# A change to a kernel

A Trainium2 kernel in raw Bass. Each change is traced through the code before it is run; then its result is given, and at the end why.

## The inputs

From the reference program:

~~~python
kernel_name = 'mk_adaln_d4_jaxref_r8_b19b7d'
~~~

The reference program's inputs, by name, type and shape:

~~~text
L0_attn_x: float32 [2, 1024, 128]
L0_attn_Wq: float32 [128, 128]
L0_attn_Wk: float32 [128, 128]
L0_attn_Wv: float32 [128, 128]
L0_attn_Wo: float32 [128, 128]
L0_attn_delta: float32 [128]
L0_attn_G1: float32 [128, 64]
L0_attn_G2: float32 [64, 128]
L0_attn_norm_w: float32 [128]
L0_ffn_w1_w: float32 [512, 128]
L0_ffn_w1_s: float32 [512]
L0_ffn_w2_w: float32 [512, 128]
L0_ffn_w2_s: float32 [512]
L0_ffn_h1_w: float32 [512, 512]
L0_ffn_h1_s: float32 [512]
L0_ffn_h2_w: float32 [512, 512]
L0_ffn_h2_s: float32 [512]
L0_ffn_w3_w: float32 [128, 512]
L0_ffn_w3_s: float32 [128]
L0_c: float32 [2, 128]
L0_wmod: float32 [128, 768]
L1_attn_Wq: float32 [128, 128]
L1_attn_Wk: float32 [128, 128]
L1_attn_Wv: float32 [128, 256]
L1_attn_Wg: float32 [128, 256]
L1_attn_gk_w1: float32 [128, 16]
L1_attn_gk_w2: float32 [16, 128]
L1_attn_gk_b2: float32 [128]
L1_attn_g_norm_w: float32 [64]
L1_attn_Wo: float32 [256, 128]
L1_ffn_W1: float32 [128, 512]
L1_ffn_b1: float32 [512]
L1_ffn_A1: float32 [3, 128, 8]
L1_ffn_B1: float32 [3, 8, 512]
L1_ffn_R1: float32 [128, 3]
L1_ffn_W2: float32 [512, 128]
L1_ffn_b2: float32 [128]
L1_ffn_A2: float32 [3, 512, 8]
L1_ffn_B2: float32 [3, 8, 128]
L1_ffn_R2: float32 [512, 3]
L1_c: float32 [2, 128]
L1_wmod: float32 [128, 768]
L2_attn_W_in: float32 [512, 128]
L2_attn_conv_w: float32 [256, 1, 4]
L2_attn_conv_b: float32 [256]
L2_attn_A_log: float32 [256, 16]
L2_attn_D: float32 [256]
L2_attn_W_out: float32 [128, 256]
L2_ffn_w1_w: float32 [512, 128]
L2_ffn_w1_s: float32 [512]
L2_ffn_w2_w: float32 [512, 128]
L2_ffn_w2_s: float32 [512]
L2_ffn_h1_w: float32 [512, 512]
L2_ffn_h1_s: float32 [512]
L2_ffn_h2_w: float32 [512, 512]
L2_ffn_h2_s: float32 [512]
L2_ffn_w3_w: float32 [128, 512]
L2_ffn_w3_s: float32 [128]
L2_c: float32 [2, 128]
L2_wmod: float32 [128, 768]
L3_attn_W_query: float32 [16, 128, 8]
L3_attn_W_key: float32 [16, 128, 8]
L3_attn_W_val: float32 [16, 128, 8]
L3_attn_W_out: float32 [16, 8, 128]
L3_ffn_Wqkv: float32 [6, 128, 3072]
L3_ffn_q_scale: float32 [6, 64]
L3_ffn_k_scale: float32 [6, 64]
L3_ffn_Wo: float32 [6, 1024, 128]
L3_ffn_ln_g: float32 [6, 128]
L3_ffn_ln_b: float32 [6, 128]
L3_ffn_W1: float32 [6, 128, 682]
L3_ffn_b1: float32 [6, 682]
L3_ffn_W2: float32 [6, 341, 128]
L3_ffn_b2: float32 [6, 128]
L3_c: float32 [2, 128]
L3_wmod: float32 [128, 768]
~~~

## The kernel

This version passes the check below. Parts that the changes do not touch are left out, as marked.

~~~python
from contextlib import ExitStack
import numpy as np
import concourse.bass as bass
from concourse import mybir
F32 = mybir.dt.float32
BF16 = mybir.dt.bfloat16
ALU = mybir.AluOpType
ACT = mybir.ActivationFunctionType
AX = mybir.AxisListType.X
P = 128
BATCH = 2
SEQ = 1024
TOK = BATCH * SEQ
TILES = TOK // P
BT = SEQ // P
BLK = 512
# ... lines 17 to 20 left out
DEPTH = 6
# ... lines 22 to 42 left out
    return sum(n for _, n in PACKS[pack])
def view(tensor, pack, name, rows=P):
    at = 0
# ... lines 46 to 53 left out
    def __init__(self, arena, at=0):
        self.arena, self.at = arena, at
    def take(self, n):
        got = self.arena[:, self.at:self.at + n]
        self.at += n
        assert self.at <= ARENA, self.at
        return got
# ... lines 61 to 92 left out
    nc.vector.tensor_copy(m.scwide[:, :, :], spread(m.sc[:, :], P)).then_inc(s["wide"], 1)
# ... lines 94 to 108 left out
    at = (l * 4 + 2 * sub + which) * 2 + b
    return m.modc[:, at:at + 1]
def gate_row(m, l, sub, b):
    at = (sub * 2 + b) * P
# ... lines 113 to 129 left out
        here = slice(4 * g, 4 * g + 4)
# ... lines 131 to 133 left out
        nc.gpsimd.tensor_tensor(m.rstd[:, here], m.rstd[:, here], m.nhalf[:, 0:4], ALU.pow).then_inc(s["rstd"], 1)
# ... lines 135 to 148 left out
def add_gated(nc, dve, m, ps, t0, n, row, tmp):
    nc.vector.tensor_tensor(tmp, ps, row, ALU.mult)
    dve.drain()
    return nc.vector.tensor_tensor(m.x[:, t0:t0 + n, :], m.x[:, t0:t0 + n, :], tmp, ALU.add)
# ... lines 153 to 167 left out
    at = (FINE + 1) * BLOCK
# ... lines 169 to 172 left out
    T = nc.tensor
# ... lines 174 to 179 left out
        bank = m.ps[:, n % 8, :]
# ... lines 181 to 199 left out
    def scores(n, pair):
        quarter, c = divmod(n, CHUNKS)
        cols = slice(c * P, (c + 1) * P)
        job = n * pairs + pair
        if job >= 3:
            pe.wait_ge(s["picked"], job - 2)
        for lev in range(LEVELS + 1):
            if c == 0 and pair == 0 and lev < LEVELS:
                pe.wait_ge(s["level"], quarter * LEVELS + lev + 1)
            for e in range(2):
                h = 2 * pair + e
                rows = slice(h * g.dk, (h + 1) * g.dk)
                if lev < LEVELS:
                    left = right = g.lev[rows, quarter % 2, lev, cols]
                else:
                    left, right = g.kT[rows, n * P:(n + 1) * P], g.qT[rows, n * P:(n + 1) * P]
                bank = 2 * (job % 3) + e
                for key, query, size, at in level_blocks(lev):
                    last = T.matmul(m.ps[key:key + size, bank, at:at + size], left[:, key:key + size],
                                    right[:, query:query + size], start=True, stop=True)
        last.then_inc(s["scored"], 1)
# ... lines 221 to 275 left out
    A = nc.scalar.activation
# ... lines 277 to 279 left out
        bank = m.ps[:, n % 8, :]
# ... lines 281 to 328 left out
    V = nc.vector
# ... lines 330 to 340 left out
    def halves(x, lev):
        return x.rearrange("p (a e b) -> p a e b", e=2, b=1 << lev)
    def differences(quarter, which):
        here = slice(quarter * SPAN4, (quarter + 1) * SPAN4)
# ... lines 345 to 362 left out
        here = slice(quarter * SPAN4, (quarter + 1) * SPAN4)
# ... lines 364 to 453 left out
    g.heads, g.dk, g.dv = (2, 64, 64) if layer == 0 else (4, 32, 64)
# ... lines 455 to 470 left out
    g.gate = a.take(TILES * g.vd).rearrange("p (a b) -> p a b", b=g.vd)
# ... lines 472 to 474 left out
    g.at = a.take(2 * g.heads * P).rearrange("p (a h b) -> p a h b", a=2, h=g.heads)
# ... lines 476 to 487 left out
    late = Carver(m.arena, a.at)
# ... lines 489 to 492 left out
    T = nc.tensor
# ... lines 494 to 567 left out
    f.w1, f.w2 = v("w1"), v("w2")
# ... lines 569 to 589 left out
    T = nc.tensor
    pe.wait_ge(m.loaded["mole"], 16)
    for t in range(TILES):
        last = T.matmul(m.ps[:, 0, t * 32:t * 32 + 27], m.hT[:, t * P:(t + 1) * P], f.ar1, start=True, stop=True)
# ... lines 594 to 611 left out
    for bank in range(6):
# ... lines 613 to 627 left out
    for bank in range(6):
# ... lines 629 to 652 left out
    V = nc.vector
# ... lines 654 to 687 left out
    for bank in range(6):
# ... lines 689 to 691 left out
        wide = m.ps[:, bank, 0:n * WIDE2].rearrange("p (a b) -> p a b", b=WIDE2)
# ... lines 693 to 698 left out
    f.w1, f.ar1, f.b1, f.b2 = v("w1"), v("ar1"), v("b1"), v("b2")
    f.w2 = v("w2").rearrange("p (a b) -> p a b", a=HB)
# ... lines 701 to 711 left out
    T = nc.tensor
# ... lines 713 to 738 left out
    A = nc.scalar.activation
# ... lines 740 to 768 left out
    V = nc.vector
# ... lines 770 to 817 left out
    f.res, f.xc, f.dt, f.bx, f.decay, f.h = (two(TOK) for _ in range(6))
# ... lines 819 to 822 left out
HEADS, KD = 16, 8
# ... lines 824 to 843 left out
def mha_tensor(nc, pe, m, s, f):
    T = nc.tensor
    pe.wait_ge(m.loaded["l3"], 16)
    for n, (kind, b, half) in enumerate(HEAD_JOBS):
# ... lines 848 to 862 left out
        bank = (par + j) % 2
# ... lines 864 to 881 left out
        for half in range(2):
# ... lines 883 to 885 left out
    def values(r, par, kt):
        n = RING * r + par
        pe.wait_ge(s["exped"], n * BT + kt + 1)
        if kt == 0:
            pe.wait_ge(s["vcopied"], n + 1)
            if not isinstance(n, int) or n >= 2:
                pe.wait_ge(s["o_read"], n - 1)
        for g in range(4):
            last = T.matmul(m.ps[32 * g:32 * g + 32, 6 + par % 2, 0:QUARTER], f.vst[par][:, kt, :],
                            f.prob[:, kt, g * QUARTER:(g + 1) * QUARTER], start=kt == 0, stop=kt == BT - 1,
                            skip_group_check=True)
        if kt == BT - 1:
            last.then_inc(s["pv"], 1)
# ... lines 899 to 906 left out
        before = pair_at(r, par, -1)
# ... lines 908 to 939 left out
def mha_scalar(nc, act, m, s, f):
    A = nc.scalar.activation
# ... lines 942 to 944 left out
        at = 6 * b
# ... lines 946 to 952 left out
        for half in range(2):
# ... lines 954 to 969 left out
    def step(r, par, first, last):
        n = RING * r + par
        for kt in range(BT):
            act.wait_ge(s["st_made"], n * BT + kt + 1)
            slot = 2 + 2 * (kt % 2)
            A(f.prob[:, kt, :].rearrange("p (a b) -> p a b", a=2), m.ps[:, slot:slot + 2, :], ACT.Exp,
              scale=float(KD) ** -0.5).then_inc(s["exped"], 1)
# ... lines 977 to 986 left out
def mha_vector(nc, dve, m, s, f):
    V = nc.vector
# ... lines 989 to 1008 left out
    def maxima(r, par):
        n = RING * r + par
        dve.drain()
        mp = f.mp[:, :].rearrange("p (a b) -> p a b", b=2)
        V.tensor_tensor(f.mcol[:, :], mp[:, :, 0], mp[:, :, 1], ALU.max).then_inc(s["maxima"], 1)
        dve.wait_ge(s["s_made"], n * S_JOBS + S_JOBS)
        if not isinstance(n, int) or n >= 1:
            dve.wait_ge(s["mparts"], n)
        V.tensor_scalar(f.mneg[:, :], m.ps[0:BT, par % 2, 0:P], -1.0, None, ALU.mult).then_inc(s["s_read"], 1)
        dve.drain().then_inc(s["mneg"], 1)
# ... lines 1019 to 1043 left out
def mha_gpsimd(nc, pool, m, s, f):
# ... lines 1045 to 1059 left out
    def split(r, par):
        G = nc.gpsimd
# ... lines 1062 to 1082 left out
def mha_sync(nc, sp, m, s, f):
    def regroup(b):
        rows = slice(b * HEADS, (b + 1) * HEADS)
        for part, (made, before) in enumerate((("rounded", 0), ("rounded", 2), ("subtracted", 2))):
# ... lines 1087 to 1102 left out
    def maxima(r, par):
        n = RING * r + par
        sp.wait_ge(s["mparts"], n + 1)
        sp.dma_start(f.scr_m[par].rearrange("s (q t) -> q s t", q=BT), f.mparts[:, :, :]).then_inc(s["mstored"], 16)
        sp.wait_ge(s["mstored"], 16 * n + 16)
        sp.dma_start(f.qst[par][MAX_AT:MAX_AT + 3, :], f.scr_m[par]).then_inc(s["mrow"][par % 2], 16)
# ... lines 1109 to 1121 left out
    sp.wait_ge(s["grouped"], 2 * 8 * 16)
# ... lines 1123 to 1126 left out
def mha_setup(m):
# ... lines 1128 to 1149 left out
    late = Carver(m.arena, a.at)
    f.recip = [late.take(P) for _ in range(BATCH)]
# ... lines 1152 to 1155 left out
DH = 64
LH = 16
INNER = LH * DH
QB = INNER // P
WIN = 32
HALF = P // 2
SPAN = WIN + HALF
KEYS = WIN + P
FRONT = WIN + 1
# ... lines 1165 to 1167 left out
GUARD = 1e-24
FF = 341
# ... lines 1170 to 1184 stand in the diff
    def project(t, at, j, rows):
        w = f.w[deep_at(t)[2] % 2]
        for half in range(2):
            last = T.matmul(m.ps[0:rows.stop - rows.start, at + half, :], f.xs[t % 2][:, rows],
                            w.wqkv[:, j * INNER + half * BLK:j * INNER + (half + 1) * BLK], start=True, stop=True)
        return last
    def queries(t):
        if t % (BATCH * BT) == 0:
            rnd = deep_at(t)[2]
            pe.wait_ge(s["weights"][rnd % 2], 16 * (rnd // 2 + 1))
# ... lines 1195 to 1202 stand in the diff
        return last
    def scores(t, j):
        c = deep_at(t)[1]
        for bank in (4, 5):
            T.matmul(m.ps[:, bank, 0:GROUP * SPAN], f.identb,
                     f.bands[:, c:c + 1, :].broadcast_to([P, GROUP, SPAN]), start=True, stop=False,
                     skip_group_check=True)
        for i in range(GROUP):
            for half in range(2):
                for e in range(2):
                    h = ORDER[GROUP * (j + e) + i]
                    rows = slice(DH * e, DH * e + DH)
                    last = T.matmul(m.ps[HALF * half:HALF * (half + 1), 4 + e, i * SPAN:(i + 1) * SPAN],
                                    f.qT[rows, h // 2, HALF * half:HALF * (half + 1)],
                                    f.kT[t % 2][rows, h // 2, HALF * half:HALF * half + SPAN], start=False, stop=True,
                                    skip_group_check=True)
                    if i == GROUP - 1 and half == 1:
                        last.then_inc(s["scored"], 1)
# ... lines 1221 to 1225 left out
    def heads(t):
# ... lines 1227 to 1234 left out
        last.then_inc(s["heads"], 1)
    def outputs(t):
        w = f.w[deep_at(t)[2] % 2]
# ... lines 1238 to 1319 stand in the diff
        turn(f.rot[t % 2], 0, 6).then_inc(s["qk_turned"], 1)
    def start():
# ... lines 1322 to 1340 stand in the diff
        scores(t, 0)
        if behind:
            pe.wait_ge(s["p_copied"], 2 * t - 1)
            pe.wait_ge(s["normed"], 2 * t)
            probs(1)
# ... lines 1346 to 1445 stand in the diff
    def wide(at, rows=P):
        return m.ps[0:rows, at:at + 2, :]
    def halves(ap):
        return ap.rearrange("p (a b) -> p a b", a=2)
    def square_queries(t):
# ... lines 1451 to 1467 stand in the diff
        act.drain().then_inc(s["staged"], 1)
    def norms(t):
        ss = f.ss[t % 2]
        act.wait_ge(s["sumsq"], t + 1)
        A(ss, ss, ACT.Ln, scale=NORM_SHIFT)
        act.drain()
        A(ss, ss, ACT.Exp, scale=-0.5).then_inc(s["rnorm"], 1)
    def turned(t):
        kT = f.kT[t % 2]
        before = repeat(f.xa[:, 0, 0:WIN], QB) if t % BT == 0 else f.kT[1 - t % 2][:, :, P:KEYS]
        A(kT[:, :, 0:WIN], before, ACT.Copy)
        act.wait_ge(s["qk_turned"], 2 * t + 1)
# ... lines 1480 to 1527 stand in the diff
                p = GROUP * j + i
                last = A(f.prob[:, p, :], m.ps[:, 4 + j % 2, i * SPAN:(i + 1) * SPAN], ACT.Exp,
# ... lines 1530 to 1539 stand in the diff
            act.wait_ge(s["p_made"], 2 * t - 1)
        exponentials(0)
        exponentials(1)
# ... lines 1543 to 1581 stand in the diff
    V.tensor_copy(f.identb, m.ident)
    V.tensor_copy(f.bands[:, 0, :], f.band0)
# ... lines 1584 to 1589 left out
    def rotate(t, j, at):
        h, c, rnd, b = deep_at(t)
        half = slice(j * INNER, (j + 1) * INNER)
        raw, tab = wide_heads(at), f.tab[rnd % 2]
# ... lines 1594 to 1596 left out
        for e in range(2):
            here, there = slice(32 * e, 32 * e + 32), slice(32 - 32 * e, 64 - 32 * e)
# ... lines 1599 to 1601 left out
    def rotate_queries(t):
        if t % (BATCH * BT) == 0:
            dve.wait_ge(s["tables"], deep_at(t)[2] + 1)
# ... lines 1605 to 1621 stand in the diff
                      m.ps[0:SPAN, PROB_AT:PROB_AT + 2, :].rearrange("p a (i b) -> p (a i) b", b=P))\
            .then_inc(s["p_copied"], 1)
    def reciprocals(t, j):
        dve.wait_ge(s["exped"], 4 * t + 2 * j + 2)
        here = f.rsum[t % 2][:, 8 * j:8 * j + 8]
        V.reciprocal(here, here).then_inc(s["recip"], 1)
    def copy_heads(t):
        dve.wait_ge(s["heads"], t + 1)
        V.tensor_copy(f.oT, m.ps[:, 6:8, :].rearrange("p a (i b) -> p (a i) b", b=P)).then_inc(s["o_copied"], 1)
    def add_y(t):
        h, c, rnd, b = deep_at(t)
# ... lines 1633 to 1696 stand in the diff
        rotate_queries(1)
# ... lines 1698 to 1706 stand in the diff
                            m.ps[:, 4 + j % 2, 0:GROUP * SPAN].rearrange("p (h k) -> p h k", h=GROUP), AX, ALU.max,
                            negate=True).then_inc(s["maxima"], 1)
        maxima(0)
        maxima(1)
        if behind:
            second_probs(t - 1)
        if ahead2:
# ... lines 1714 to 1769 stand in the diff
    def normalise(t, j):
        pool.wait_ge(s["recip"], 2 * t + j + 1)
        here = f.prob[:, 8 * j:8 * j + 8, :]
        G.tensor_tensor(here, here, spread(f.rsum[t % 2][:, 8 * j:8 * j + 8], SPAN), ALU.mult).then_inc(s["normed"], 1)
    def add_sines(t, j):
        pool.wait_ge(s["products"], 2 * t + j + 1)
        here = slice(j * INNER, (j + 1) * INNER)
        G.tensor_tensor(f.rot[t % 2][:, here], f.rot[t % 2][:, here], f.sin[:, here], ALU.add)
    def scale(t):
# ... lines 1779 to 1781 left out
        G.tensor_tensor(r, r, spread(f.ss[t % 2], DH), ALU.mult).then_inc(s["rotated"], 1)
    def tables(rnd, first):
        w, tab = f.w[rnd % 2], f.tab[rnd % 2]
        scale = w.ks if first else w.qs
        G.tensor_tensor(tab[:, :, first, :], tab[:, :, first, :], repeat(scale, BT), ALU.mult)
# ... lines 1787 to 1810 stand in the diff
        tables(0, 0)
        tables(0, 2)
        pool.drain().then_inc(s["tables"], 1)
        add_sines(1, 0)
# ... lines 1815 to 1825 stand in the diff
        if t + 2 < VISITS:
# ... lines 1827 to 1829 left out
        if b == 1 and rnd + 1 < DEPTH:
            if c == 3:
                pool.wait_ge(s["weights"][(rnd + 1) % 2], 16 * ((rnd + 1) // 2 + 1))
                pool.wait_ge(s["rotary"], 32 if rnd == 0 else 16 * (rnd + 2))
                tables(rnd + 1, 0)
            elif c == 4:
                tables(rnd + 1, 2)
                pool.drain().then_inc(s["tables"], 1)
# ... lines 1838 to 1865 stand in the diff
    f.band, f.band0 = view(m.packs["const"], "const", "band"), view(m.packs["const"], "const", "band0")
# ... lines 1867 to 1872 left out
        w.wqkv, w.w1, w.b1, w.b2, w.qs, w.ks, w.lng, w.lnb = (
            view(buf, "deep", name) for name in ("wqkv", "w1", "b1", "b2", "qs", "ks", "lng", "lnb"))
        w.wo = view(buf, "deep", "wo").rearrange("p (a b) -> p a b", a=QB)
        w.w2 = view(buf, "deep", "w2").rearrange("p (a b) -> p a b", a=3)
        f.w.append(w)
    old = Carver(m.packs["tern"])
    f.xa, f.xb = (old.take(BATCH * (FRONT + SEQ)).rearrange("p (b t) -> p b t", b=BATCH) for _ in range(2))
# ... lines 1880 to 1894 left out
    f.mean, f.centre = a.take(P), a.take(P)
    f.eps, f.spare = a.take(1), a.take(1)
# ... lines 1897 to 1906 stand in the diff
        def sb(name, shape, dt=F32):
# ... lines 1908 to 1912 left out
        m.ps = ctx.enter_context(nc.psum_tensor("ps", [P, 8, BLK], F32))
# ... lines 1914 to 1916 left out
        m.packs = {k: sb("pack_" + k, [P, columns(k)]) for k in ("const", "l0", "tern", "l1", "mole", "l2", "l3")}
# ... lines 1918 to 1920 left out
        m.grow = sb("grow", [P, LAYERS, 4 * P])
        m.stats = sb("stats", [P, TILES, 6])
        m.mv = sb("mv", [P, TILES, 2])
        m.rstd = sb("rstd", [P, TILES])
# ... lines 1925 to 1927 left out
        first = Carver(m.arena)
# ... lines 1929 to 1933 left out
        m.loaded = {k: sem("loaded_" + k) for k in list(m.packs) + ["mod", "x"]}
# ... lines 1935 to 1944 left out
        ffn_s = [tern, sems("mole", MOLE_SEMS), tern, sems("deep", DEEP_SEMS)]
# ... lines 1946 to 1948 left out
        def _(sp):
            sp.dma_start(m.packs["const"][:, :], d["const"]).then_inc(m.loaded["const"], 16)
            sp.dma_start(wmod, d["mod"]).then_inc(m.loaded["mod"], 16)
            sp.dma_start(m.x[:, :, :], d["x"].rearrange("b (t p) f -> p (b t) f", p=P)).then_inc(m.loaded["x"], 16)
            sp.dma_start(m.masks[:, :], d["masks"]).then_inc(m.loaded["x"], 16)
            for k in ("l0", "tern", "l1", "mole", "l2", "l3"):
                sp.dma_start(m.packs[k][:, :], d[k]).then_inc(m.loaded[k], 16)
            sp.wait_ge(m.stage_done, ENGINES * 5)
            sp.dma_start(m.packs["tern"][:, :], d["tern2"]).then_inc(m.loaded["tern"], 16)
            sp.wait_ge(m.stage_done, ENGINES * 14)
# ... lines 1959 to 2024 left out
def pad(a, rows=P):
# ... lines 2026 to 2046 left out
def rotary_tables():
    half = np.arange(0, 64, 2, dtype=np.float32)
# ... lines 2049 to 2053 left out
    scale = np.power(base[None, :], power[:, None]).astype(np.float32)
    scale = np.concatenate([scale, scale], -1)
# ... lines 2056 to 2063 left out
    first = seen & ((j >= 0) | (i >= 64))
    big = np.float32(-1e30)
    return np.where(seen, np.float32(0), big), np.where(first, np.float32(0), big)
def kernel(**inputs):
# ... lines 2068 to 2108 left out
    def halves(b):
        return np.concatenate([col(b[:341]), col(b[341:])], axis=1)
# ... lines 2111 to 2123 left out
~~~

## The check

Each version is built for the chip and then run in the instruction-level simulator with its race detector on. The run must end, and the outputs must be finite and agree with the reference within bounds. A version can fail by a data race, a semaphore race, a deadlock, NaN or inf, wrong values, a read of memory that it has not written, or a refusal by the build. The simulator fills memory that was never written with NaN and refuses most reads of bytes that still belong to an earlier tile. The race detector takes semaphore waits and drains, with what follows from them, as order. Queue order serves between TensorE's matmuls and transposes, except in the row-tile case below; on another engine it does not order a compute instruction's write after an earlier compute instruction's read, whatever the distance. It also counts as data races, when nothing orders them, two engines on one PSUM bank and 32-partition quadrant, reads included; two matmuls from different row tiles of one tiling mode into one bank and quadrant; and two Pool instructions in which different Q7 cores both read or both write the same 16 partitions, the cores being counted from each operand's start partition. A wait on an engine's compute instruction covers its earlier compute instructions. Most reads of SBUF or PSUM bytes last written under another tensor's name are refused, padding included.

## Change 1, to the kernel above

~~~diff
--- before.py
+++ after.py
@@ -1170,15 +1170,18 @@
 FF_ROWS = [P, P, FF - 2 * P]
 HALVES = DEPTH * BATCH
 VISITS = HALVES * BT
+BLOCKS = VISITS // 4
 Q_AT, K_AT = 2, 0
-V0_AT, V1_AT = 2, 2
+V_AT = 2
 PROB_AT = 0
 HEADS_AT = 6
-START_V = (4, 6)
+START_V = 4
 def deep_at(t):
     h, c = divmod(t, BT)
     rnd, b = divmod(h, BATCH)
     return h, c, rnd, b
+def v_moves(t):
+    return sum(2 + (u % BT != 0) for u in range(t % 2, t + 1, 2))
 def deep_tensor(nc, pe, m, s, f):
     T = nc.tensor
     pe.wait_ge(s["ready"], 1)
@@ -1195,8 +1198,8 @@
         project(t, Q_AT, 0, slice(WIN, KEYS)).then_inc(s["qk_made"], 1)
     def keys(t):
         project(t, K_AT, 1, slice(WIN, KEYS)).then_inc(s["qk_made"], 1)
-    def values(t, half, at):
-        project(t, at, 2, slice(HALF * half, HALF * half + SPAN)).then_inc(s["v_made"], 1)
+    def values(t, at):
+        project(t, at, 2, slice(WIN, KEYS)).then_inc(s["v_made"], 1)
     def turn(src, k0, bank):
         for i in range(4):
             last = T.transpose(m.ps[:, bank, i * P:(i + 1) * P], src[:, (k0 + i) * P:(k0 + i + 1) * P], m.ident)
@@ -1238,82 +1241,67 @@
         for k in range(QB):
             last = T.matmul(m.ps[:, 6, 0:P], w.wo[:, k, :], f.oT[:, k, :], start=k == 0, stop=k == QB - 1)
         last.then_inc(s["y"], 1)
-    def centre(e, i, bank):
-        T.matmul(m.ps[:, bank, :], f.centre, f.xc[i], start=True, stop=True).then_inc(s["filled"], 1)
-    def variance(e, i, bank):
-        T.matmul(m.ps[:, bank, :], f.mean, f.dev[i], start=True, stop=True).then_inc(s["filled"], 1)
-    def first(e, i, k, gate, bank):
-        w, rows = f.w[e // BATCH % 2], FF_ROWS[k]
+    def centre(n, bank):
+        T.matmul(m.ps[:, bank, :], f.centre, f.xc[n % 2], start=True, stop=True).then_inc(s["filled"], 1)
+    def variance(n, bank):
+        T.matmul(m.ps[:, bank, :], f.mean, f.dev, start=True, stop=True).then_inc(s["filled"], 1)
+    def first(n, k, gate, bank):
+        w, rows = f.w[n // 4 % 2], FF_ROWS[k]
         at = gate * FF + k * P
-        T.matmul(m.ps[0:rows, bank, :], w.w1[:, at:at + rows], f.xc[i], start=True, stop=True).then_inc(s["filled"], 1)
-    def second(e, i, bank):
-        w = f.w[e // BATCH % 2]
+        T.matmul(m.ps[0:rows, bank, :], w.w1[:, at:at + rows], f.xc[n % 2], start=True, stop=True)\
+            .then_inc(s["filled"], 1)
+    def second(n, bank):
+        w = f.w[n // 4 % 2]
         for k, rows in enumerate(FF_ROWS):
-            last = T.matmul(m.ps[:, bank, :], w.w2[0:rows, k, :], f.gl[3 * i + k][0:rows, :], start=k == 0, stop=k == 2)
+            last = T.matmul(m.ps[:, bank, :], w.w2[0:rows, k, :], f.gl[k][0:rows, :], start=k == 0, stop=k == 2)
         last.then_inc(s["filled"], 1)
-    def ffn_pair(e, c):
-        if c == 1:
-            pe.wait_ge(s["shifted"], 2 * e + 2)
-            centre(e, 0, 7)
-            centre(e, 1, 6)
-        elif c == 2:
-            variance(e, 1, 7)
-            pe.wait_ge(s["hn"], 2 * e + 1)
-            first(e, 0, 0, 1, 6)
-        elif c == 3:
-            first(e, 0, 2, 1, 7)
-            pe.wait_ge(s["hn"], 2 * e + 2)
-            first(e, 1, 0, 1, 6)
-        elif c == 4:
-            first(e, 1, 2, 1, 7)
-            first(e, 0, 0, 0, 6)
-        elif c == 5:
-            first(e, 0, 2, 0, 7)
-            first(e, 1, 0, 0, 6)
-        elif c == 6:
-            first(e, 1, 1, 0, 7)
-            first(e, 1, 2, 0, 6)
-    def ffn_one(e, c):
-        if c == 1:
-            pe.wait_ge(s["c_read"], 4 * e + 4)
-            variance(e, 0, 7)
-        elif c == 2:
-            pe.wait_ge(s["rstd"], 4 * e + 3)
-            first(e, 0, 1, 1, 7)
-            pe.wait_ge(s["g_copied"], 6 * e + 1)
-        elif c == 3:
-            pe.wait_ge(s["g_copied"], 6 * e + 3)
-            first(e, 1, 1, 1, 7)
-            pe.wait_ge(s["g_copied"], 6 * e + 4)
-        elif c == 4:
-            pe.wait_ge(s["g_copied"], 6 * e + 6)
-            first(e, 0, 1, 0, 7)
-            pe.wait_ge(s["glu"], 6 * e + 1)
-        elif c == 5:
-            pe.wait_ge(s["glu"], 6 * e + 3)
-            second(e, 0, 7)
-            pe.wait_ge(s["glu"], 6 * e + 4)
-        elif c == 6:
-            pe.wait_ge(s["glu"], 6 * e + 6)
-            second(e, 1, 7)
-    def ffn_taken(e, c):
-        if c == 1:
-            pe.wait_ge(s["rstd"], 4 * e + 1)
-        elif c == 2:
-            pe.wait_ge(s["g_copied"], 6 * e + 2)
-        elif c == 3:
-            pe.wait_ge(s["g_copied"], 6 * e + 5)
-        elif c == 4:
-            pe.wait_ge(s["glu"], 6 * e + 2)
-        elif c == 5:
-            pe.wait_ge(s["added"], 2 * e + 1)
-        elif c == 6:
-            pe.wait_ge(s["added"], 2 * e + 2)
-    def turn_rotated(t, y_read, e, c):
+    def ffn(t):
+        q, r = divmod(t, 4)
+        if r == 0 and q >= 2:
+            first(q - 2, 1, 1, 2)
+            first(q - 2, 2, 1, 3)
+        elif r == 1 and q >= 1:
+            pe.wait_ge(s["shifted"], q)
+            centre(q - 1, 2)
+            if q >= 2:
+                first(q - 2, 0, 0, 3)
+        elif r == 2 and q >= 1:
+            pe.wait_ge(s["c_read"], 2 * q)
+            variance(q - 1, 2)
+            if q >= 2:
+                first(q - 2, 2, 0, 3)
+        elif r == 3 and q >= 1:
+            if q >= 2:
+                pe.wait_ge(s["glu"], 3 * (q - 2) + 3)
+                second(q - 2, 2)
+            pe.wait_ge(s["hn"], q)
+            first(q - 1, 0, 1, 3)
+    def ffn_third(t):
+        q, r = divmod(t, 4)
+        if r == 1 and q >= 2:
+            pe.wait_ge(s["o_copied"], t)
+            first(q - 2, 1, 0, 7)
+    def ffn_taken(t):
+        q, r = divmod(t, 4)
+        if r == 0 and q >= 2:
+            pe.wait_ge(s["g_copied"], 3 * (q - 2) + 3)
+        elif r == 1 and q >= 1:
+            pe.wait_ge(s["c_read"], 2 * (q - 1) + 1)
+            if q >= 2:
+                pe.wait_ge(s["glu"], 3 * (q - 2) + 1)
+        elif r == 2 and q >= 1:
+            pe.wait_ge(s["rstd"], 2 * (q - 1) + 1)
+            if q >= 2:
+                pe.wait_ge(s["glu"], 3 * (q - 2) + 3)
+        elif r == 3 and q >= 1:
+            if q >= 2:
+                pe.wait_ge(s["added"], q - 1)
+            pe.wait_ge(s["g_copied"], 3 * (q - 1) + 1)
+    def turn_rotated(t, y_read):
         turn(f.rot[t % 2], 8, 4)
         turn(f.rot[t % 2], 12, 5).then_inc(s["qk_turned"], 1)
-        if e >= 0:
-            ffn_taken(e, c)
+        if t % 4 == 2 and t >= 10:
+            pe.wait_ge(s["glu"], 3 * (t // 4 - 2) + 2)
         turn(f.rot[t % 2], 4, 7)
         if y_read:
             pe.wait_ge(s["added_y"], y_read)
@@ -1322,19 +1310,18 @@
         pe.wait_ge(s["staged"], 1)
         queries(0)
         keys(0)
-        values(0, 0, START_V[0])
-        values(0, 1, START_V[1])
+        values(0, START_V)
         pe.wait_ge(s["staged"], 2)
         pe.wait_ge(s["q_squared"], 1)
         queries(1)
-        pe.wait_ge(s["products"], 2)
+        pe.wait_ge(s["k_squared"], 1)
         keys(1)
-        pe.wait_ge(s["v_copied"], 2)
+        pe.wait_ge(s["v_copied"], 1)
         pe.wait_ge(s["rotated"], 1)
-        turn_rotated(0, 0, -1, 0)
+        turn_rotated(0, 0)
     def visit(t):
-        h, c, rnd, b = deep_at(t)
         behind, ahead2, ahead1 = t > 0, t + 2 < VISITS, t + 1 < VISITS
+        gelu = t % 4 == 1 and t > 8
         pe.wait_ge(s["turned"], t + 1)
         if behind:
             pe.wait_ge(s["exped"], 4 * t)
@@ -1346,100 +1333,96 @@
         if ahead2:
             pe.wait_ge(s["staged"], t + 3)
             if behind:
-                pe.wait_ge(s["v_copied"], 2 * t + 2)
+                pe.wait_ge(s["v_copied"], t + 1)
             else:
                 pe.wait_ge(s["q_squared"], t + 2)
             queries(t + 2)
         if behind:
-            pe.wait_ge(s["v_copied"], 2 * t)
+            pe.wait_ge(s["v_spread"][(t - 1) % 2], 16 * v_moves(t - 1))
             pe.wait_ge(s["p_copied"], 2 * t)
             heads(t - 1)
+        if not gelu:
+            pe.wait_ge(s["exped"], 4 * t + 2)
+            scores(t, 2)
         if ahead2:
             if not behind:
-                pe.wait_ge(s["products"], 2 * t + 4)
+                pe.wait_ge(s["k_squared"], t + 2)
             keys(t + 2)
-        if h > 0 and 1 <= c <= 6:
-            pe.wait_ge(s["o_copied"], t)
-            ffn_pair(h - 1, c)
-        pe.wait_ge(s["exped"], 4 * t + 2)
-        scores(t, 2)
-        if ahead1:
-            if ahead2:
-                pe.wait_ge(s["q_squared"], t + 3)
-            else:
-                pe.wait_ge(s["v_copied"], 2 * t + 2)
-            values(t + 1, 0, V0_AT)
+            pe.wait_ge(s["q_squared"], t + 3)
+        else:
+            pe.wait_ge(s["v_copied"], t + 1)
+        ffn(t)
+        if gelu:
+            pe.wait_ge(s["exped"], 4 * t + 2)
+            scores(t, 2)
+        ffn_third(t)
         if behind:
-            if h > 0 and 1 <= c <= 6:
-                ffn_one(h - 1, c)
             pe.wait_ge(s["o_copied"], t)
             outputs(t - 1)
         if ahead1:
             pe.wait_ge(s["rotated"], t + 2)
             pe.wait_ge(s["exped"], 4 * t + 4)
-            turn_rotated(t + 1, t, h - 1, c)
+            turn_rotated(t + 1, t)
         if ahead2:
-            pe.wait_ge(s["products"], 2 * t + 6)
+            pe.wait_ge(s["k_squared"], t + 3)
         pe.wait_ge(s["normed"], 2 * t + 1)
         probs(0)
         if ahead1:
-            pe.wait_ge(s["v_copied"], 2 * t + 3)
-            values(t + 1, 1, V1_AT)
+            ffn_taken(t)
+            values(t + 1, V_AT)
     def end(t):
         pe.wait_ge(s["exped"], 4 * t + 4)
         pe.wait_ge(s["p_copied"], 2 * t + 1)
         pe.wait_ge(s["normed"], 2 * t + 2)
         probs(1)
+        pe.wait_ge(s["v_spread"][t % 2], 16 * v_moves(t))
         pe.wait_ge(s["p_copied"], 2 * t + 2)
         heads(t)
         pe.wait_ge(s["o_copied"], t + 1)
         outputs(t)
-    def final(i):
+    def final(i, bank):
         for t in range(4 * i, 4 * i + 4):
             b, c = divmod(t, BT)
-            last = T.transpose(m.ps[:, 2 + i % 2, (t % 4) * P:(t % 4 + 1) * P],
+            last = T.transpose(m.ps[:, bank, (t % 4) * P:(t % 4 + 1) * P],
                                f.xa[:, b, FRONT + c * P:FRONT + (c + 1) * P], m.ident)
         last.then_inc(s["final"], 1)
-    def last_ffn(e):
-        pe.wait_ge(s["shifted"], 2 * e + 2)
-        centre(e, 0, 0)
-        centre(e, 1, 1)
-        final(0)
-        final(1)
-        pe.wait_ge(s["c_read"], 4 * e + 4)
-        variance(e, 0, 4)
-        variance(e, 1, 5)
-        pe.wait_ge(s["hn"], 2 * e + 1)
-        first(e, 0, 0, 1, 6)
-        first(e, 0, 1, 1, 7)
-        pe.wait_ge(s["rstd"], 4 * e + 4)
-        first(e, 0, 2, 1, 4)
-        pe.wait_ge(s["hn"], 2 * e + 2)
-        first(e, 1, 0, 1, 5)
-        first(e, 1, 1, 1, 0)
-        first(e, 1, 2, 1, 1)
-        for k, bank in enumerate((6, 7, 4)):
-            pe.wait_ge(s["g_copied"], 6 * e + k + 1)
-            first(e, 0, k, 0, bank)
-        pe.wait_ge(s["g_copied"], 6 * e + 4)
-        first(e, 1, 0, 0, 5)
-        pe.wait_ge(s["g_copied"], 6 * e + 5)
-        pe.wait_ge(s["glu"], 6 * e + 3)
-        second(e, 0, 0)
-        pe.wait_ge(s["g_copied"], 6 * e + 6)
-        first(e, 1, 1, 0, 1)
-        first(e, 1, 2, 0, 6)
-        pe.wait_ge(s["added"], 2 * e + 1)
-        final(2)
-        pe.wait_ge(s["glu"], 6 * e + 6)
-        second(e, 1, 7)
-        pe.wait_ge(s["added"], 2 * e + 2)
-        final(3)
     start()
     for t in range(VISITS):
         visit(t)
+    n = BLOCKS - 1
+    pe.wait_ge(s["added"], n - 1)
+    first(n - 1, 1, 1, 2)
+    pe.wait_ge(s["g_copied"], 3 * (n - 1) + 1)
+    first(n - 1, 2, 1, 3)
     end(VISITS - 1)
-    last_ffn(HALVES - 1)
+    pe.wait_ge(s["shifted"], n + 1)
+    centre(n, 4)
+    first(n - 1, 0, 0, 5)
+    pe.wait_ge(s["g_copied"], 3 * n)
+    first(n - 1, 1, 0, 2)
+    pe.wait_ge(s["added_y"], VISITS)
+    final(0, 6)
+    pe.wait_ge(s["c_read"], 2 * n + 2)
+    variance(n, 3)
+    first(n - 1, 2, 0, 0)
+    pe.wait_ge(s["glu"], 3 * n)
+    second(n - 1, 1)
+    pe.wait_ge(s["hn"], n + 1)
+    first(n, 0, 1, 7)
+    first(n, 1, 1, 4)
+    first(n, 2, 1, 5)
+    pe.wait_ge(s["added"], n)
+    final(1, 1)
+    first(n, 0, 0, 2)
+    pe.wait_ge(s["rstd"], 2 * n + 1)
+    first(n, 1, 0, 3)
+    first(n, 2, 0, 0)
+    pe.wait_ge(s["glu"], 3 * n + 1)
+    final(2, 6)
+    pe.wait_ge(s["glu"], 3 * n + 3)
+    second(n, 7)
+    pe.wait_ge(s["added"], n + 1)
+    final(3, 1)
 def deep_scalar(nc, act, m, s, f):
     A = nc.scalar.activation
     act.wait_ge(s["ready"], 1)
@@ -1451,17 +1434,12 @@
         act.wait_ge(s["products"], 2 * t + 1)
         A(halves(f.sq[:, 0:INNER]), wide(Q_AT), ACT.Square).then_inc(s["q_squared"], 1)
     def square_keys(t):
-        act.wait_ge(s["qk_made"], 2 * t + 2)
+        act.wait_ge(s["products"], 2 * t + 2)
         A(halves(f.sq[:, INNER:2 * INNER]), wide(K_AT), ACT.Square).then_inc(s["k_squared"], 1)
-    def first_values(t, at):
-        act.wait_ge(s["v_made"], 2 * t + 1)
-        A(halves(f.v[t % 2][0:SPAN, 0, :]), wide(at, SPAN), ACT.Copy).then_inc(s["v_copied"], 1)
     def stage(t):
         h, c, rnd, b = deep_at(t)
-        if h >= BATCH and c == 0:
-            act.wait_ge(s["added"], 2 * (h - BATCH) + 1)
-        if h >= BATCH and c == BT // 2:
-            act.wait_ge(s["added"], 2 * (h - BATCH) + 2)
+        if h >= BATCH and c % 4 == 0:
+            act.wait_ge(s["added"], t // 4 - 2 * BATCH + 1)
         to = f.xs[t % 2]
         A(to[0:64, :], f.xa[0:64, b, 1 + c * P:1 + c * P + KEYS], ACT.Copy)
         A(to[64:P, :], f.xa[64:P, b, c * P:c * P + KEYS], ACT.Copy)
@@ -1480,48 +1458,43 @@
         A(kT[:, :, WIN:KEYS], m.ps[:, 4:6, :].rearrange("p a (i b) -> p (a i) b", b=P), ACT.Copy)
         act.wait_ge(s["qk_turned"], 2 * t + 2)
         A(f.qT, m.ps[:, 6:8, :].rearrange("p a (i b) -> p (a i) b", b=P), ACT.Copy).then_inc(s["turned"], 1)
-    def square_centred(e, i):
-        act.wait_ge(s["c_read"], 4 * e + 2)
-        A(f.dev[i], f.xc[i], ACT.Square).then_inc(s["c_read"], 1)
-    def log_variance(e, i, bank):
-        act.wait_ge(s["filled"], 18 * e + 3 + i)
-        A(f.dev[i], m.ps[:, bank, :], ACT.Ln, bias=f.eps).then_inc(s["rstd"], 1)
-    def root(i):
-        A(f.dev[i], f.dev[i], ACT.Exp, scale=-0.5).then_inc(s["rstd"], 1)
-    def gelus(e, i):
+    def square_centred(n):
+        act.wait_ge(s["c_read"], 2 * n + 1)
+        A(f.dev, f.xc[n % 2], ACT.Square).then_inc(s["c_read"], 1)
+    def log_variance(n, bank):
+        act.wait_ge(s["filled"], f.fills["variance", n, 0])
+        A(f.dev, m.ps[:, bank, :], ACT.Ln, bias=f.eps).then_inc(s["rstd"], 1)
+    def root():
+        A(f.dev, f.dev, ACT.Exp, scale=-0.5).then_inc(s["rstd"], 1)
+    def gelus(n):
         for k, rows in enumerate(FF_ROWS):
-            act.wait_ge(s["g_copied"], 6 * e + 3 * i + k + 1)
-            A(f.gl[3 * i + k][0:rows, :], f.gl[3 * i + k][0:rows, :], ACT.Gelu).then_inc(s["gelu"], 1)
-    def ffn_early(e, c):
-        if c == 2:
-            root(0)
-        elif c == 3:
-            root(1)
-        elif c in (4, 5):
-            gelus(e, c - 4)
+            act.wait_ge(s["g_copied"], 3 * n + k + 1)
+            A(f.gl[k][0:rows, :], f.gl[k][0:rows, :], ACT.Gelu).then_inc(s["gelu"], 1)
+    def ffn_early(t):
+        q, r = divmod(t, 4)
+        if r == 1 and q >= 2:
+            gelus(q - 2)
             act.preload_act_table_set(EXP_LN)
-    def ffn_mid(e, c):
-        if c == 1:
-            square_centred(e, 0)
-            square_centred(e, 1)
-        elif c == 2:
-            log_variance(e, 1, 7)
+        elif r == 2 and q >= 1:
+            square_centred(q - 1)
+        elif r == 3 and q >= 1:
+            act.drain()
+            root()
     def start():
         act.wait_ge(s["weights"][0], 16)
         A(f.spare, f.eps, ACT.Copy)
         act.preload_act_table_set(EXP_LN)
         stage(0)
         stage(1)
+        square_queries(0)
         square_keys(0)
-        square_queries(0)
-        first_values(0, START_V[0])
         norms(0)
+        square_queries(1)
         square_keys(1)
-        square_queries(1)
         turned(0)
     def visit(t):
-        h, c, rnd, b = deep_at(t)
         behind, ahead2, ahead1 = t > 0, t + 2 < VISITS, t + 1 < VISITS
+        gelu = t % 4 == 1 and t > 8
         def exponentials(j):
             act.wait_ge(s["maxima"], 4 * t + j + 1)
             for i in range(GROUP):
@@ -1530,10 +1503,9 @@
                          bias=f.nmax[t % 2][:, p:p + 1], accum_out=f.rsum[t % 2][:, p:p + 1])
             last.then_inc(s["exped"], 1)
         if ahead2:
-            act.wait_ge(s["v_made"], 2 * t + 2)
+            act.wait_ge(s["v_made"], t + 1)
             stage(t + 2)
-        if h > 0:
-            ffn_early(h - 1, c)
+        ffn_early(t)
         if ahead1:
             norms(t + 1)
         if behind:
@@ -1543,39 +1515,39 @@
         if ahead2:
             act.wait_ge(s["sumsq"], t + 2)
             square_queries(t + 2)
-            square_keys(t + 2)
-        if h > 0:
-            ffn_mid(h - 1, c)
+            if gelu:
+                square_keys(t + 2)
         if behind:
             act.wait_ge(s["p_made"], 2 * t)
         exponentials(2)
         exponentials(3)
-        if h > 0 and c == 1:
-            log_variance(h - 1, 0, 7)
+        if ahead2 and not gelu:
+            square_keys(t + 2)
+        if t % 4 == 2 and t >= 4:
+            log_variance(t // 4 - 1, 2)
         if ahead1:
-            first_values(t + 1, V0_AT)
             turned(t + 1)
         act.wait_ge(s["p_made"], 2 * t + 1)
         A(f.pT[0:SPAN, 0:8, :], wide(PROB_AT, SPAN).rearrange("p a (i b) -> p (a i) b", b=P),
           ACT.Copy).then_inc(s["p_copied"], 1)
-    def last_ffn(e):
-        square_centred(e, 0)
-        square_centred(e, 1)
-        for i in range(2):
-            log_variance(e, i, 4 + i)
-            act.drain()
-            root(i)
-        for i in range(2):
-            gelus(e, i)
     start()
     for t in range(VISITS):
         visit(t)
-    last_ffn(HALVES - 1)
+    n = BLOCKS - 1
+    gelus(n - 1)
+    square_centred(n)
+    act.preload_act_table_set(EXP_LN)
+    log_variance(n, 3)
+    act.drain()
+    root()
+    gelus(n)
 def deep_vector(nc, dve, m, s, f):
     V = nc.vector
     for x in (f.xa, f.xb):
         V.memset(x[:, :, 0:FRONT], 0.0)
     V.tensor_copy(f.xa[:, :, FRONT:FRONT + SEQ], m.hT[:, :].rearrange("p (b t) -> p b t", b=BATCH))
+    for v in f.v:
+        V.memset(v[0:WIN, 0, :], 0.0)
     V.memset(f.mean, 1.0 / P)
     V.memset(f.eps, EPS)
     V.tensor_scalar(f.centre, m.ident, -1.0 / P, None, ALU.add)
@@ -1605,17 +1577,18 @@
         dve.wait_ge(s["qk_made"], 2 * t + 1)
         rotate(t, 0, Q_AT).then_inc(s["products"], 1)
     def rotate_keys(t):
-        dve.wait_ge(s["k_squared"], t + 1)
+        dve.wait_ge(s["qk_made"], 2 * t + 2)
         rotate(t, 1, K_AT).then_inc(s["products"], 1)
     def sums(t):
-        dve.wait_ge(s["q_squared"], t + 1)
+        dve.wait_ge(s["k_squared"], t + 1)
         V.tensor_reduce(f.ss[t % 2], by_heads(f.sq), AX, ALU.add)
         dve.drain()
         V.tensor_scalar(f.ss[t % 2], f.ss[t % 2], GUARD, None, ALU.max).then_inc(s["sumsq"], 1)
-    def second_values(t, at):
-        dve.wait_ge(s["v_made"], 2 * t + 2)
-        V.tensor_copy(f.v[t % 2][0:SPAN, 1, :].rearrange("p (a b) -> p a b", a=2), m.ps[0:SPAN, at:at + 2, :])\
-            .then_inc(s["v_copied"], 1)
+    def copy_values(t, at):
+        dve.wait_ge(s["v_made"], t + 1)
+        if t >= 2:
+            dve.wait_ge(s["v_spread"][(t - 1) % 2], 16 * v_moves(t - 1))
+        V.tensor_copy(f.vraw[t % 2].rearrange("p (a b) -> p a b", a=2), m.ps[:, at:at + 2, :]).then_inc(s["v_copied"], 1)
     def second_probs(t):
         dve.wait_ge(s["p_made"], 2 * t + 2)
         V.tensor_copy(f.pT[0:SPAN, 8:16, :],
@@ -1633,64 +1606,49 @@
         here = slice(FRONT + c * P, FRONT + (c + 1) * P)
         dve.wait_ge(s["y"], t + 1)
         V.tensor_tensor(f.xb[:, b, here], m.ps[:, 6, 0:P], f.xa[:, b, here], ALU.add).then_inc(s["added_y"], 1)
-    def copy_centred(e, i, bank):
-        dve.wait_ge(s["filled"], 18 * e + i + 1)
-        V.tensor_copy(f.xc[i], m.ps[:, bank, :]).then_inc(s["c_read"], 1)
-    def copy_gate(e, i, k, bank):
-        w, rows = f.w[e // BATCH % 2], FF_ROWS[k]
-        dve.wait_ge(s["filled"], 18 * e + 5 + 3 * i + k)
-        V.tensor_scalar(f.gl[3 * i + k][0:rows, :], m.ps[0:rows, bank, :], w.b1[0:rows, 3 + k:4 + k], None, ALU.add)\
+    def copy_centred(n, bank):
+        dve.wait_ge(s["filled"], f.fills["centre", n, 0])
+        V.tensor_copy(f.xc[n % 2], m.ps[:, bank, :]).then_inc(s["c_read"], 1)
+    def copy_gate(n, k, bank):
+        w, rows = f.w[n // 4 % 2], FF_ROWS[k]
+        dve.wait_ge(s["filled"], f.fills["gate", n, k])
+        V.tensor_scalar(f.gl[k][0:rows, :], m.ps[0:rows, bank, :], w.b1[0:rows, 3 + k:4 + k], None, ALU.add)\
             .then_inc(s["g_copied"], 1)
-    def gated(e, i, k, bank):
-        w, rows = f.w[e // BATCH % 2], FF_ROWS[k]
-        n = 3 * i + k
-        dve.wait_ge(s["filled"], 18 * e + 11 + n + (n >= 4))
-        dve.wait_ge(s["gelu"], 6 * e + n + 1)
-        gl = f.gl[n][0:rows, :]
-        V.scalar_tensor_tensor(gl, m.ps[0:rows, bank, :], w.b1[0:rows, k:k + 1], gl, ALU.add, ALU.mult)\
-            .then_inc(s["glu"], 1)
-    def add_second(e, i, bank):
-        w, b = f.w[e // BATCH % 2], e % BATCH
-        here = slice(FRONT + i * BLK, FRONT + (i + 1) * BLK)
-        dve.wait_ge(s["filled"], 18 * e + 15 + 3 * i)
+    def gated(n, k, bank):
+        w, rows = f.w[n // 4 % 2], FF_ROWS[k]
+        dve.wait_ge(s["filled"], f.fills["value", n, k])
+        dve.wait_ge(s["gelu"], 3 * n + k + 1)
+        V.scalar_tensor_tensor(f.gl[k][0:rows, :], m.ps[0:rows, bank, :], w.b1[0:rows, k:k + 1], f.gl[k][0:rows, :],
+                               ALU.add, ALU.mult).then_inc(s["glu"], 1)
+    def add_second(n, bank):
+        w, b = f.w[n // 4 % 2], n // 2 % BATCH
+        here = slice(FRONT + n % 2 * BLK, FRONT + (n % 2 + 1) * BLK)
+        dve.wait_ge(s["filled"], f.fills["second", n, 0])
         V.scalar_tensor_tensor(f.xa[:, b, here], m.ps[:, bank, :], w.b2, f.xb[:, b, here], ALU.add, ALU.add)\
             .then_inc(s["added"], 1)
-    def ffn_pair(e, c):
-        if c == 1:
-            copy_centred(e, 0, 7)
-            copy_centred(e, 1, 6)
-        elif c == 2:
-            copy_gate(e, 0, 0, 6)
-        elif c == 3:
-            copy_gate(e, 0, 2, 7)
-            copy_gate(e, 1, 0, 6)
-        elif c == 4:
-            copy_gate(e, 1, 2, 7)
-            gated(e, 0, 0, 6)
-        elif c == 5:
-            gated(e, 0, 2, 7)
-            gated(e, 1, 0, 6)
-        elif c == 6:
-            gated(e, 1, 1, 7)
-            gated(e, 1, 2, 6)
-    def ffn_one(e, c):
-        if c == 2:
-            copy_gate(e, 0, 1, 7)
-        elif c == 3:
-            copy_gate(e, 1, 1, 7)
-        elif c == 4:
-            gated(e, 0, 1, 7)
-        elif c == 5:
-            add_second(e, 0, 7)
-        elif c == 6:
-            add_second(e, 1, 7)
+    def ffn(t):
+        q, r = divmod(t, 4)
+        if r == 0 and q >= 2:
+            copy_gate(q - 2, 1, 2)
+            copy_gate(q - 2, 2, 3)
+        elif r == 1 and q >= 1:
+            copy_centred(q - 1, 2)
+            if q >= 2:
+                gated(q - 2, 0, 3)
+                gated(q - 2, 1, 7)
+        elif r == 2 and q >= 2:
+            gated(q - 2, 2, 3)
+        elif r == 3 and q >= 1:
+            if q >= 2:
+                add_second(q - 2, 2)
+            copy_gate(q - 1, 0, 3)
     def start():
         rotate_queries(0)
         rotate_keys(0)
         sums(0)
         V.tensor_tensor(f.rot[0], f.rot[0], f.sin, ALU.add)
         dve.drain()
-        second_values(0, START_V[1])
+        copy_values(0, START_V)
         dve.wait_ge(s["rnorm"], 1)
         V.tensor_tensor(by_heads(f.rot[0]), by_heads(f.rot[0]), spread(f.ss[0], DH), ALU.mult)\
             .then_inc(s["rotated"], 1)
@@ -1698,9 +1656,8 @@
         rotate_keys(1)
         sums(1)
     def visit(t):
-        h, c, rnd, b = deep_at(t)
         behind, ahead2, ahead1 = t > 0, t + 2 < VISITS, t + 1 < VISITS
-        late = h > 0 and c in (4, 5)
+        gelu = t % 4 == 1 and t > 8
         def maxima(j):
             dve.wait_ge(s["scored"], 4 * t + j + 1)
             V.tensor_reduce(f.nmax[t % 2][:, GROUP * j:GROUP * (j + 1)],
@@ -1714,56 +1671,60 @@
             if not behind:
                 dve.wait_ge(s["rotated"], 2)
             rotate_queries(t + 2)
-        if not late:
+        if gelu:
+            copy_heads(t - 1)
+            if ahead2:
+                rotate_keys(t + 2)
             reciprocals(t, 0)
-        if behind:
-            copy_heads(t - 1)
-        if h > 0:
-            ffn_pair(h - 1, c)
-        if late:
+            maxima(2)
+            maxima(3)
+        else:
             reciprocals(t, 0)
-        maxima(2)
-        maxima(3)
-        if ahead2:
-            rotate_keys(t + 2)
-        if h > 0:
-            ffn_one(h - 1, c)
+            if behind:
+                copy_heads(t - 1)
+            maxima(2)
+            maxima(3)
+            if ahead2:
+                rotate_keys(t + 2)
+        ffn(t)
         if behind:
             add_y(t - 1)
         reciprocals(t, 1)
         if ahead2:
             sums(t + 2)
         if ahead1:
-            second_values(t + 1, V1_AT)
+            copy_values(t + 1, V_AT)
     def end(t):
         second_probs(t)
         copy_heads(t)
         add_y(t)
-    def final(i):
+    def final(i, bank):
         dve.wait_ge(s["final"], i + 1)
-        add_gated(nc, dve, m, m.ps[:, 2 + i % 2, :].rearrange("p (a b) -> p a b", a=4), 4 * i, 4,
+        add_gated(nc, dve, m, m.ps[:, bank, :].rearrange("p (a b) -> p a b", a=4), 4 * i, 4,
                   repeat(gate_row(m, 3, FFN, i // 2), 4), f.sq[:, i * BLK:(i + 1) * BLK].rearrange("p (a b) -> p a b", a=4))
-    def last_ffn(e):
-        copy_centred(e, 0, 0)
-        copy_centred(e, 1, 1)
-        final(0)
-        final(1)
-        for n, bank in enumerate((6, 7, 4, 5, 0, 1)):
-            copy_gate(e, n // 3, n % 3, bank)
-        for k, bank in enumerate((6, 7, 4)):
-            gated(e, 0, k, bank)
-        gated(e, 1, 0, 5)
-        add_second(e, 0, 0)
-        gated(e, 1, 1, 1)
-        gated(e, 1, 2, 6)
-        add_second(e, 1, 7)
-        final(2)
-        final(3)
     start()
     for t in range(VISITS):
         visit(t)
+    n = BLOCKS - 1
+    copy_gate(n - 1, 1, 2)
+    copy_gate(n - 1, 2, 3)
     end(VISITS - 1)
-    last_ffn(HALVES - 1)
+    copy_centred(n, 4)
+    gated(n - 1, 0, 5)
+    gated(n - 1, 1, 2)
+    final(0, 6)
+    gated(n - 1, 2, 0)
+    add_second(n - 1, 1)
+    copy_gate(n, 0, 7)
+    copy_gate(n, 1, 4)
+    copy_gate(n, 2, 5)
+    final(1, 1)
+    gated(n, 0, 2)
+    gated(n, 1, 3)
+    gated(n, 2, 0)
+    final(2, 6)
+    add_second(n, 7)
+    final(3, 1)
 def deep_gpsimd(nc, pool, m, s, f):
     G = nc.gpsimd
     pool.wait_ge(s["ready"], 1)
@@ -1787,24 +1748,20 @@
         for e in range(2):
             here, there = slice(32 * e, 32 * e + 32), slice(32 - 32 * e, 64 - 32 * e)
             G.tensor_tensor(tab[:, :, first + 1, here], tab[:, :, first + 1, here], repeat(scale[:, there], BT), ALU.mult)
-    def shift(e):
-        b = e % BATCH
-        pool.wait_ge(s["added_y"], BT * (e + 1))
+    def shift(n):
+        b, at = n // 2 % BATCH, FRONT + n % 2 * BLK
+        pool.wait_ge(s["added_y"], 4 * n + 4)
         pool.drain()
-        for i in range(2):
-            at = FRONT + i * BLK
-            G.tensor_copy(f.xc[i][0:64, :], f.xb[0:64, b, at:at + BLK])
+        G.tensor_copy(f.xc[n % 2][0:64, :], f.xb[0:64, b, at:at + BLK])
         pool.drain()
-        for i in range(2):
-            at = FRONT + i * BLK - 1
-            G.tensor_copy(f.xc[i][64:P, :], f.xb[64:P, b, at:at + BLK])
-        pool.drain().then_inc(s["shifted"], 2)
-    def normed_tokens(e, i):
-        w = f.w[e // BATCH % 2]
-        pool.wait_ge(s["rstd"], 4 * e + 2 * i + 2)
-        G.tensor_tensor(f.xc[i], f.xc[i], f.dev[i], ALU.mult)
+        G.tensor_copy(f.xc[n % 2][64:P, :], f.xb[64:P, b, at - 1:at - 1 + BLK])
+        pool.drain().then_inc(s["shifted"], 1)
+    def normed_tokens(n):
+        w, xc = f.w[n // 4 % 2], f.xc[n % 2]
+        pool.wait_ge(s["rstd"], 2 * n + 2)
+        G.tensor_tensor(xc, xc, f.dev, ALU.mult)
         pool.drain()
-        G.tensor_scalar(f.xc[i], f.xc[i], w.lng, w.lnb, ALU.mult, ALU.add).then_inc(s["hn"], 1)
+        G.tensor_scalar(xc, xc, w.lng, w.lnb, ALU.mult, ALU.add).then_inc(s["hn"], 1)
     def start():
         pool.wait_ge(s["weights"][0], 16)
         pool.wait_ge(s["rotary"], 32)
@@ -1815,11 +1772,10 @@
         add_sines(1, 1)
     def visit(t):
         h, c, rnd, b = deep_at(t)
-        if h > 0:
-            if c == 1:
-                shift(h - 1)
-            elif c in (2, 3):
-                normed_tokens(h - 1, c - 2)
+        if t >= 4 and t % 4 == 1:
+            shift(t // 4 - 1)
+        elif t >= 4 and t % 4 == 3:
+            normed_tokens(t // 4 - 1)
         if t + 1 < VISITS:
             scale(t + 1)
         normalise(t, 0)
@@ -1838,28 +1794,39 @@
     start()
     for t in range(VISITS):
         visit(t)
-    shift(HALVES - 1)
-    normed_tokens(HALVES - 1, 0)
-    normed_tokens(HALVES - 1, 1)
+    shift(BLOCKS - 1)
+    normed_tokens(BLOCKS - 1)
 def deep_sync(nc, sp, m, s, f):
     def rotary(par):
         sp.dma_start(f.tab_flat[par], m.d["rotary"]).then_inc(s["rotary"], 16)
     def weights(rnd):
         sp.dma_start(f.wbuf[rnd % 2], m.d["deep"][rnd]).then_inc(s["weights"][rnd % 2], 16)
+    def spread_values(t):
+        raw, v = f.vraw[t % 2], f.v
+        sp.wait_ge(s["v_copied"], t + 1)
+        sp.dma_start(v[t % 2][WIN:SPAN, 0, :], raw[0:HALF, :]).then_inc(s["v_spread"][t % 2], 16)
+        sp.dma_start(v[t % 2][0:SPAN, 1, :], raw[WIN:P, :]).then_inc(s["v_spread"][t % 2], 16)
+        if t % BT != BT - 1:
+            if t >= 1:
+                sp.wait_ge(s["heads"], t)
+            sp.dma_start(v[(t + 1) % 2][0:WIN, 0, :], raw[P - WIN:P, :]).then_inc(s["v_spread"][(t + 1) % 2], 16)
     rotary(0)
     weights(0)
     rotary(1)
     weights(1)
-    for rnd in range(2, DEPTH):
-        sp.wait_ge(s["products"], 2 * BATCH * BT * (rnd - 1))
-        rotary(rnd % 2)
-        sp.wait_ge(s["added"], 4 * (rnd - 1))
-        weights(rnd)
+    for t in range(VISITS):
+        spread_values(t)
+        h, c, rnd, b = deep_at(t)
+        if b == 1 and c == BT - 1 and rnd + 2 < DEPTH:
+            rotary(rnd % 2)
+        if b == 0 and c == BT - 1 and 0 < rnd and rnd + 1 < DEPTH:
+            sp.wait_ge(s["added"], 4 * rnd)
+            weights(rnd + 1)
     sp.wait_ge(s["rotary"], 16 * DEPTH)
 EXP_LN = "natural_log_exp_and_others"
 DEEP_SEMS = ("rotary", "weights0", "weights1", "ready", "staged", "tables", "qk_made", "products", "q_squared", "k_squared",
              "sumsq", "rnorm", "rotated", "qk_turned", "turned", "scored", "maxima", "exped", "p_made", "p_copied", "v_made",
-             "v_copied", "heads", "normed", "recip", "o_copied", "y", "added_y", "shifted", "filled", "c_read", "rstd", "hn",
+             "v_copied", "v_spread0", "v_spread1", "heads", "normed", "recip", "o_copied", "y", "added_y", "shifted", "filled", "c_read", "rstd", "hn",
              "g_copied", "gelu", "glu", "added", "final")
 def deep_setup(m):
     f = Memory()
@@ -1897,10 +1864,15 @@
     f.ss = [a.take(2 * LH) for _ in range(2)]
     f.nmax = [a.take(LH) for _ in range(2)]
     f.rsum = [a.take(LH) for _ in range(2)]
-    spare = [m.grow[:, l, :] for l in range(3)] + [m.packs["l1"][:, i * BLK:(i + 1) * BLK] for i in range(2)]
+    spare = [m.grow[:, 2, :], m.packs["mole"][:, INNER:INNER + BLK], old.take(BLK)]
     spare += [m.packs[name][:, 0:BLK] for name in ("l0", "l2", "l3")]
-    spare += [m.packs["mole"][:, INNER:INNER + BLK], old.take(BLK)]
-    f.xc, f.dev, f.gl = spare[0:2], spare[2:4], spare[4:10]
+    f.xc, f.dev, f.gl = spare[0:2], spare[2], spare[3:6]
+    f.vraw = [m.packs["l1"][:, 0:INNER], m.grow[:, 0:2, :].rearrange("p a b -> p (a b)")]
+    order = []
+    for q in range(1, BLOCKS + 2):
+        order += [("gate", q - 2, 1), ("gate", q - 2, 2), ("centre", q - 1, 0), ("value", q - 2, 0), ("value", q - 2, 1),
+                  ("variance", q - 1, 0), ("value", q - 2, 2), ("second", q - 2, 0), ("gate", q - 1, 0)]
+    f.fills = {fill: i + 1 for i, fill in enumerate(o for o in order if 0 <= o[1] < BLOCKS)}
     return f
 def build(nc, d, out):
     with ExitStack() as ctx:
~~~

### Trace

1. Hunks in order.
   - Constants: V at banks 2-3, START_V 4, BLOCKS = 96 // 4 = 24, and `v_moves`.
   - PE: `values` projects all 128 tokens once, the FFN runs per 512-token block (`ffn`, `ffn_third`, `ffn_taken`), and the visit order and tail are new.
   - ACT: squares of keys wait on `products`; value copies are gone; per-block gelu, log and root.
   - DVE: memset of `v[0:WIN,0]`, `copy_values` into `vraw`, new `ffn` and tail.
   - Pool: `shift` and `normed_tokens` per block.
   - SP: `spread_values` DMAs on `v_spread`, and new places for rotary and weights.
   - Setup: `xc`, `dev`, `gl` and `vraw` re-carved, and `f.fills`.

2. Spread shapes. `v[WIN:SPAN,0]` takes raw[0:64], 64 rows to 64. `v[0:SPAN,1]` takes raw[32:128], 96 to 96. The next tile's `v[0:WIN,0]` takes raw[96:128]. Half 0 covers tokens -32..63 and half 1 covers 32..127, as the old `slice(HALF*half, HALF*half+SPAN)` did. Partitions come from dim 0 alone, as the Trainium skill's DMA page demands.

3. Counts. Buffer t%2 gets two DMAs from tile t, and one from t-1 when t%8 != 0. `v_moves`: t=0 gives 2, t=1 gives 3, t=2 gives 5, t=8 gives 2+3+3+3+2 = 13. These agree.
   Could a later DMA fill a wait on this count? The skill's warning about sharing one DMA semaphore is met, because each wait takes the full total up to its tile, and SP issues the next DMA on that semaphore only behind its `v_copied` and `heads` waits, which follow PE's and DVE's waits on this count.

4. Is a buffer overwritten under a reader? spread(t)'s first two DMAs need `v_copied` t+1, hence values(t) on PE, issued in visit t-1 after heads(t-2). The third waits on heads(t-1).
   `copy_values(t)` rewrites vraw[t%2]. Its own wait covers spread(t-2)'s third DMA. The first two were awaited by PE before heads(t-2), ahead of `v_made`. All ordered.

5. Are rows 0:32 at a sequence start written? At t=0 DVE memsets them, and `v_copied` carries the order to SP and PE. At t=8 they hold finite old data. band0 keeps j<0 only for i>=64, so those probabilities are exp of about -1e30, which is 0. No NaN and no wrong value.

6. SP's blocking waits. At t = 16rnd+7, SP waits for `added` 4*rnd. Block 4rnd-1 is added at q = 4rnd+1, r=3, which is visit 16rnd+7. That visit needs only v_moves(t-1) for heads and v_moves(t) in copy_values(t+1), both issued before the wait. No cycle.
   That wait also covers the last readers of the old weights. The pool needs the new ones at t = 16rnd+11, later. Rounds 2..5 are loaded by rnd 1..4.

7. Rotary lost `products`. Does something replace it? At t = 16rnd+15 the call follows `sp.wait_ge(s["v_copied"], t + 1)`. DVE's copy_values(t) is in visit t-1 and rotate(t) in visit t-2, and a wait covers the engine's earlier instructions. Six increments give 16*DEPTH.

8. Fills against PE order. Per q: r0 gates 1 and 2; r1 centre, value 0, then value 1 by `ffn_third`; r2 variance, value 2; r3 second, then gate 0 of q-1. The list is the same. q=1 leaves centre, variance, gate 0 of block 0. The tail order for n=23 matches q=24 and q=25 after filtering.

9. Banks 2-3 in a visit. queries(t+2) wait for `v_copied` t+1. The FFN waits for `q_squared` t+3, and square_queries itself waits for `products`, so both readers are done. Before values(t+1), `ffn_taken` waits:
   - r0: g_copied 3(q-2)+3.
   - r1: c_read 2(q-1)+1 and glu 3(q-2)+1.
   - r2: rstd 2(q-1)+1 and glu 3(q-2)+3.
   - r3: added q-1 and g_copied 3(q-1)+1.
   
   Each is the last reader. At t=94 and 95 the `else` waits on `v_copied` t+1 instead, which clears the same banks.

10. Bank 7 at t=9: `first(0,1,0,7)` follows `o_copied` 9. turn_rotated(10) has 10%4 == 2 and 10 >= 10, so it waits for glu 2, which is gated(0,1). Closed. Banks 0-1: keys follow `p_copied` 2t, and probs(0) follows `k_squared` t+3, which implies `products`.

11. Deadlock in the gelu visit t=9. PE: heads(8), keys(11), q_squared 12, FFN, exped 38, scores(9,2), o_copied 9. DVE: copy_heads(8), rotate_keys(11), reciprocals, maxima 2 and 3, ffn. ACT: gelus, exponentials 0 and 1, squares of 11, exponentials 2 and 3. Gelus need g_copied 3 from visit 8. Every wait points back.
    In visit 10, ACT's log_variance follows exponentials and square_keys; PE waits for rstd only after turn_rotated and probs(0). No loop. In visit 11, PE waits for hn; pool's normed_tokens comes first in its visit and ACT's root precedes its exponentials.

12. FFN buffers. shift(n) rewrites xc[n%2], read last by first(n-2,2,0) at t=4n+2; it waits for added_y 4n+4, whose outputs came later on PE. `dev` is rewritten by square_centred(n+1), behind centre(n+1), which PE issues after the hn wait covering the pool's read. gl[k] is rewritten after add_second(n-1). Stage at t=16 needs added 1, given in visit 11.

13. Tail banks: centre 4 after exped; value 0 in 5; gates 1 and 2 in 2 and 3; variance 3 after g_copied 69; value 2 in 0; second(22) in 1; then 7, 4, 5 behind c_read 48 and glu 69. final(1,1) waits for added 23, final(2,6) for glu 70 (after DVE's final(0)), final(3,1) for added 24. final(0) and final(1) need blocks 20 and 21, covered by added 22. DVE's tail order meets PE's without a cycle.

14. Memory: vraw[0] is l1[0:1024], previously two 512-column spares. vraw[1] is grow layers 0-1, also two spares. mole and `old` slices are unchanged. How `s["v_spread"]` is grouped from its two names, and the dtype of `f.v`, stand in left-out lines.

15. Weighing: no fault was met in the printed lines. The riskiest new access is the third spread DMA into the other v buffer, closed by `sp.wait_ge(s["heads"], t)` together with the exact `v_moves` totals. The forecast is a pass, with residual doubt about the left-out lines.

Verdict before the run: it passes the check (chance of passing: 80 in 100).

### Result

The version passed the check. It also gave the right result on a Trainium2 chip.

## Why change 1 passed

A near version failed with a data race:

~~~text
RaceCondition: Single-core race (core 0)
READ(pack_tern) without proper synchronization with prior op WRITE(pack_tern) which is Activation instruction #3357, but this READ is only synchronized with Activation instructions through #3356.
Prior Instruction I-25651 : ACT Activation wait:S[deep_filled]>=198 out=[dt.float32@pack_tern_set+5252:[[5776, 128], [1, 512]]] in=[dt.float32@ps_set+1024:[[4096, 128], [1, 512]], dt.float32@arena_set+32356:[[32700, 128], [1, 1]], 1, 0] func=ActivationFunctionType.Ln  update:S[deep_rstd]++1
[cut]
~~~

From that version to this one:

~~~diff
--- before.py
+++ after.py
@@ -1479,4 +1479,5 @@
             square_centred(q - 1)
         elif r == 3 and q >= 1:
+            act.drain()
             root()
     def start():
~~~

The easiest break is ScalarE's read of `f.dev` after its own write: `log_variance` writes it with Ln in the r=2 visit, and `root()` reads it in the next.

Usually `act.wait_ge(s["v_made"], t + 1)` already covers this, because PE issues `values` after `ffn_taken`'s wait on `rstd`. That wait stands under `if ahead2`, so it is skipped in visit 95, where `root()` comes before any other wait of the visit. The other waits between the two instructions do not follow from the Ln: `qk_turned` and `p_made` come from PE work issued before the `rstd` wait.

The near version's message fits exactly. In `f.fills`, 198 is the variance of block 22 (3 + 21·9 + 6), written in visit 94. `pack_tern` holds `f.dev`, from `old.take(BLK)`. Being synchronized through #3356 matches the last exponential, whose `exped` PE awaited before `turn_rotated`. The read is `root()` in visit 95, the next access to `f.dev` after that Ln. The added `act.drain()` orders it.

The deciding rule comes from the check and the message: queue order alone does not order a ScalarE read after ScalarE's own write. The earlier kernel had `act.drain()` in `last_ffn`; its other roots followed a `v_made` wait.

Copies run between the Ln and the Exp, and whether a chip would read stale data there is not shown.

The trace in hindsight. The forecast was right, but no step examined the access that the near version shows to be fragile. Step 12 follows `dev` from block to block, to `square_centred(n+1)`, and skips the Ln write and the Exp read within one block. Step 11 mentions root only for deadlock. The `act.drain()` in `ffn_early` is not mentioned.

Recounted: 13 moves at t=8, `exped` 38, `c_read` 48, `glu` 70 and visit 4n+11 all hold.

Step 14 left open the grouping of `s["v_spread"]` and the dtype of `f.v`, both in left-out lines. The pass shows that neither fails the check. The reported chip run also gave the right result.

To carry over. When a software pipeline is re-spaced, check each same-engine write and later read in the last visits, where waits under conditions such as `ahead2` vanish; a drain that looks redundant in a middle trip may be the only order there.
